# A change to a kernel

A Trainium2 kernel in raw Bass. Each change is traced through the code before it is run; then its result is given, and at the end why.

## The inputs

From the reference program:

~~~python
kernel_name = 'mk_adaln_ffn_d2_seqx_r8_82e8f0'
~~~

The reference program's inputs, by name, type and shape:

~~~text
x: float32 [8, 128, 512]
itok_B_0_7: int32 [8]
itok_B_3_7: int32 [8]
L0_cond_W: float32 [512, 512]
L0_cond_Wr: float32 [8, 512]
L0_cond_A: float32 [8, 16, 512]
L0_cond_B: float32 [8, 512, 16]
L0_ffn_qweight_gu: uint32 [64, 2752]
L0_ffn_qzeros_gu: uint32 [4, 344]
L0_ffn_scales_gu: float32 [4, 2752]
L0_ffn_g_idx_gu: int32 [512]
L0_ffn_qweight_down: uint32 [172, 512]
L0_ffn_qzeros_down: uint32 [10, 64]
L0_ffn_scales_down: float32 [10, 512]
L0_ffn_g_idx_down: int32 [1376]
L1_cond_weight: float32 [8, 512, 512]
L1_ffn_ln_w: float32 [512]
L1_ffn_gate_w: float32 [1792, 512]
L1_ffn_up_w: float32 [1792, 512]
L1_ffn_down_w: float32 [512, 1792]
~~~

## The kernel

This version passes the check below. Parts that the changes do not touch are left out, as marked.

~~~python
from contextlib import ExitStack
import concourse.bass as bass
import numpy as np
from concourse import mybir
F32 = mybir.dt.float32
F32R = mybir.dt.float32r
BF16 = mybir.dt.bfloat16
I32 = mybir.dt.int32
U32 = mybir.dt.uint32
U8 = mybir.dt.uint8
ALU = mybir.AluOpType
ACT = mybir.ActivationFunctionType
P = 128
NBATCH, SEQ, D = 8, 128, 512
T = NBATCH * SEQ
HALF = 512
NH = T // HALF
KD = D // P
E, R = 8, 16
# ... lines 20 to 22 left out
FT0 = -(-F0 // P)
G_GU, G_DN = D // GROUP, F0 // GROUP
F1 = 1792
FT1 = F1 // P
CH0 = (6, 5)
NPAIR = NBATCH // 2
D0_CHUNK = (4, 4, 3)
D1_UNITS = 8
D1_CHUNKS = KD * FT1 // D1_UNITS
EPS = 1e-5
# ... lines 33 to 38 stand in the diff
C_ID, C_IOTA, C_OGU, C_EPS, C_END = 0, P, P + E, P + E + FT0 * KD, P + E + FT0 * KD + 1
def need(eng, sem, value):
    if not isinstance(value, int) or value > 0:
        eng.wait_ge(sem, value)
def halves(ap):
    return ap.rearrange("p (h t) -> p h t", h=NH)
def build(nc, a, out):
    with ExitStack() as ctx:
        def sb(name, shape, dt):
            return ctx.enter_context(nc.sbuf_tensor(name, shape, dt))
        def sem(name):
            return ctx.enter_context(nc.semaphore(name))
        def region(kb, name, shape, dt):
            with ExitStack() as below:
                if kb:
                    below.enter_context(nc.sbuf_tensor(f"below_{name}", [P, int(kb * 256)], F32))
                return below.enter_context(nc.sbuf_tensor(name, shape, dt))
        dn_work = region(0, "dn_work", [P, 2 * KD * T], F32)
        act_hi = region(0, "act_hi", [P, KD, T], F32R)
        act_lo = region(16, "act_lo", [P, KD, T], F32R)
        h_hi = region(32, "h_hi", [P, YT + 4, T], F32R)
        h_lo = region(92, "h_lo", [P, YT + 4, T], F32R)
        ring_hi = region(152, "ring_hi", [P, 2, 1024], F32R)
        ring_lo = region(160, "ring_lo", [P, 2, 1024], F32R)
        raw = region(168, "raw", [P, 2, 1024], F32)
        sil = region(176, "sil", [P, 2, 1024], F32)
# ... lines 65 to 88 stand in the diff
        sh8 = shifts[:, 0:1].bitcast(U8)[:, 0:1]
        sh32 = shifts[:, 1:2]
        gidx = sb("gidx", [P, KD + FT0], I32)
# ... lines 92 to 96 left out
        st_b = sb("st_b", [P, 2, BLK], F32)
        ids = sb("ids", [P, NBATCH], I32)
        aid = sb("aid", [1, 3 * NBATCH], I32)
        aidf = sb("aidf", [1, 2 * NBATCH], F32)
# ... lines 101 to 134 left out
        ps = ctx.enter_context(nc.psum_tensor("ps", [P, 8, HALF], F32))
# ... lines 136 to 153 left out
        s_raw = {p: [sem(f"s_raw_{p}{s}") for s in range(2)] for p in ("gu0", "gu1")}
# ... lines 155 to 157 left out
        s_dnib, s_dzl, s_dzh, s_dn, s_wd = (sem(n) for n in ("s_dnib", "s_dzl", "s_dzh", "s_dn", "s_wd"))
        s_whi = sem("s_whi")
        s_wlo = sem("s_wlo")
        s_gate = sem("s_gate")
        s_ring = sem("s_ring")
        s_silu, s_hm, s_hhi, s_hlo = (sem(n) for n in ("s_silu", "s_hm", "s_hhi", "s_hlo"))
        s_res = sem("s_res")
        s_xr = sem("s_xr")
# ... lines 166 to 173 stand in the diff
        s_htwo = sem("s_htwo")
        s_half = sem("s_half")
        s_tz = {i: sem(f"s_tz{i}") for i in (1, 2, 3, 4)}
        s_sum = {i: sem(f"s_sum{i}") for i in (1, 2, 3, 4)}
# ... lines 178 to 182 left out
        s_ring1 = sem("s_ring1")
        s_fhi, s_flo = sem("s_fhi"), sem("s_flo")
# ... lines 185 to 191 stand in the diff
            return ad_at[b if b < 6 else b - 5]
# ... lines 193 to 199 stand in the diff
            return slice(P * q, P * q + P)
        def in_blocks(ap):
            return ap.rearrange("p b (k t) -> p b k t", k=2)
        def z_block(i):
            if i in (1, 2):
                return ze_hi[:, i - 1, :], ze_lo[:, i - 1, :]
            return zt_hi[:, Z_OF[i], :], zt_lo[:, Z_OF[i], :]
        def d0_unit(e):
            pr, c = divmod(e, len(D0_CHUNK))
            k0 = sum(D0_CHUNK[:c])
            return tab_dn[:, k0:k0 + D0_CHUNK[c], BLK * pr:BLK * pr + BLK]
        def d0_ring(ring, e):
            n = BLK * D0_CHUNK[e % len(D0_CHUNK)]
            return ring[:, (FT0 + e) % 2, 0:n].rearrange("p (k n) -> p k n", n=BLK)
        def h1_tile(low, high, i):
            return low[:, i, :] if i < 10 else high[:, i - 10, :]
        def h1_hi_tile(i):
# ... lines 217 to 227 stand in the diff
            def load_x(i):
                k, t = X_PIECES[i]
                sp.dma_start(res[:, k, t], a["xT"][:, k, t]).then_inc(s_x[i], 16)
            def load_w0(c):
                slot, n = W0_PIECES[c]
                sp.dma_start(raw[:, slot, n], a["w0T"][:, 2 * D * slot + n.start:2 * D * slot + n.stop]).then_inc(s_w0[c], 16)
            load_x(0)
            sp.dma_start(ab_raw[:, 0:512], a["aT"]).then_inc(s_ab, 16)
            load_x(1)
            sp.dma_start(wr[:, :, :], a["wrT"]).then_inc(s_wr, 16)
# ... lines 238 to 242 left out
            sp.dma_start(ab_raw[:, 512:1024], a["bT"]).then_inc(s_b, 16)
            def load_gu1(i, s):
                sp.dma_start(raw1[s][:, 0:4, :].rearrange("p b n -> p (b n)"),
                             a["gu1"][bass.ds(i, 1), :, :].rearrange("o p n -> (o p) n")).then_inc(s_raw["gu1"][s], 16)
# ... lines 247 to 250 left out
            sp.wait_ge(s_xlo, NX)
            sp.wait_ge(s_xhi, NX)
# ... lines 253 to 260 left out
            def load_qd(k):
                sp.dma_start(qd[:, k % 3, :], a["qw_dn"][k, :, :]).then_inc(s_qd[k % 3], 16)
            sp.wait_ge(s_y, KD)
            for k in range(3):
                load_qd(k)
            need(sp, s_wf, FT0)
            sp.dma_start(res[:, :, :], a["xT"]).then_inc(s_xr, 16)
            sp.wait_ge(s_aok, 1)
            rows = [sp.value_load(aid[0:1, 2 * NBATCH + b:2 * NBATCH + b + 1], min_val=0, max_val=NBATCH - 1)
                    for b in range(NBATCH)]
            def load_adapter(b):
                sp.dma_start(adapter(b)[2][:, :], a["w1T"][bass.ds(rows[b], 1), :, :].rearrange("o p n -> (o p) n")).then_inc(s_ad[b], 16)
            for k in range(3, FT0):
                sp.wait_ge(s_dn, k - 2)
                load_qd(k)
# ... lines 276 to 291 stand in the diff
            def load_d1(c):
                sp.dma_start(d1_raw[:, c % 2, :], a["d1"][c, :, :]).then_inc(s_dw[c % 2], 16)
            for c in range(D1_CHUNKS):
                raw_free(sp, Q["d1"] + (c if c > 1 else 0))
                load_d1(c)
            for m in range(KD - 1):
# ... lines 298 to 305 stand in the diff
            pool.dma_start(cst[:, :], a["cst"]).then_inc(s_cst, 16)
            pool.dma_start(gidx[:, :], a["gidx"]).then_inc(s_gi, 16)
            pool.dma_start(ids[:, :], a["ids"].partition_broadcast(P)).then_inc(s_id, 16)
            pool.dma_start(aid[:, 0:NBATCH], a["aids"].partition_broadcast(1)).then_inc(s_aid, 16)
# ... lines 310 to 318 left out
            def scales_gu(i, s):
# ... lines 320 to 322 left out
                for k in range(KD):
                    gather(raw[:, s, 256 * k:256 * k + 256], a["sc_gu"], idx_cur[:, s, k:k + 1], s_raw["gu0"][s])
            def tables_dn(first, last):
                for k in range(first, min(last, FT0)):
# ... lines 327 to 330 left out
            scales_gu(1, 1)
            pool.wait_ge(s_y, KD)
# ... lines 333 to 345 stand in the diff
                need(pool, s_sum[1], g + 1)
# ... lines 347 to 367 stand in the diff
                act.activation(dst, src, ACT.Copy).then_inc(done, 1)
            def x_hi(i):
                piece, k, t = X_SPLITS[i]
                act.wait_ge(s_x[piece], 16)
                hi(act_hi[:, k, t], res[:, k, t], s_xhi)
            def w0_hi_part(c):
                slot, n = W0_PIECES[c]
                act.wait_ge(s_w0[c], 16)
                hi(h_hi[:, slot, n], raw[:, slot, n], s_whi0)
            x_hi(0)
            act.wait_ge(s_ab, 16)
            hi(h_hi[:, 2, 0:512], ab_raw[:, 0:512], s_whi0)
# ... lines 380 to 390 left out
            act.activation(log_T.rearrange("e (h t) -> e h t", h=NH), ps[0:2 * E, 2:4, :], ACT.Copy).then_inc(s_logT, 1)
            act.wait_ge(s_hA, 1)
            act.wait_ge(s_wlo0, 4)
            act.activation(halves(hA_full), ps[:, 6:8, :], ACT.Copy).then_inc(s_hAc, 1)
# ... lines 395 to 407 left out
            def w_hi_dn(e):
                act.wait_ge(s_wd, (4, 8, FT0)[min(e, 2)])
                act.wait_ge(*((s_ring, Q["d0"] + e - 1) if e < 5 else (s_htwo, 2)))
                hi(d0_ring(ring_hi, e), d0_unit(e), s_whi)
            def silu(i, s, base):
                need(act, s_gate, i + base + 1)
                need(act, s_hlo, i + base - 1)
                act.activation(halves(sil[:, s, :]), ps[:, 4 * s:4 * s + 2, :], ACT.Silu).then_inc(s_silu, 1)
# ... lines 416 to 430 left out
            with loop(act, 1, FT0 // 2 - 1) as j:
                for s in range(2):
                    i = 2 * j + s
                    gu_step(i, s, 0, lambda: w_hi_gu(i + 2, s))
            gu_step(FT0 - 3, 0, 0, lambda: w_hi_gu(FT0 - 1, 0))
# ... lines 436 to 456 stand in the diff
            adapter_hi(4)
            act.wait_ge(s_cst, 16)
            act.activation(col[:, 3 * NBATCH:3 * NBATCH + 1], cst[:, C_EPS:C_EPS + 1], ACT.Sqrt)
            for hf in range(NH):
                for k in range(2, KD):
                    r_hi(k, slice(HALF * hf, HALF * hf + HALF), 2 * hf + k + 1)
                if hf == 0:
                    adapter_hi(5)
            def square(b):
                act.wait_ge(s_z, b + 1)
                need(act, s_zt, b - 3)
                act.activation(zn[:, b % 4, :], ps[:, z_bank(b), :], ACT.Square, accum_out=col[:, b:b + 1]).then_inc(s_sq, 1)
# ... lines 469 to 486 stand in the diff
                need(act, slot_free, value)
                hi(ring1_hi[s][:, :], raw1[s][:, 1:8, :].rearrange("p b n -> p (b n)"), s_whi)
            def snap_1(g, s):
                need(act, s_p[1], g + 1)
                need(act, s_hm0, g - 1)
                act.activation(snap[s][:, 0, :], ps[:, g_bank(s, 0), :], ACT.Copy).then_inc(s_s1, 1)
            def snap_2(g, s):
                need(act, s_p[6], g + 1)
                need(act, s_hm1, g - 1)
                act.activation(snap[s][:, 1, :], ps[:, g_bank(s, 0), :], ACT.Copy).then_inc(s_s2, 1)
            def snap_5(g, s):
                need(act, s_p[5], g + 1)
                need(act, s_hm1, g - 1)
                act.activation(snap[s][:, 2, :], ps[:, g_bank(s, 2), :], ACT.Copy).then_inc(s_s5, 1)
            def silu_0(g, s):
                need(act, s_c11, g + 1)
                act.activation(snap[s][:, 0, :], snap[s][:, 0, :], ACT.Silu).then_inc(s_silu0, 1)
            def silu_1(g, s):
                need(act, s_c12, g + 1)
                act.activation(snap[s][:, 1, :], snap[s][:, 1, :], ACT.Silu).then_inc(s_silu1, 1)
            def d1_w_hi(c):
                act.wait_ge(s_dw[c % 2], 16 * (c // 2 + 1))
                if c < 2:
# ... lines 510 to 547 stand in the diff
            silu_1(0, 0)
            snap_5(1, 1)
            w1_hi(2, 0, s_p[4], 1)
            snap_2(1, 1)
            silu_1(1, 1)
            def frame(g, s, weights):
                snap_1(g, s)
# ... lines 555 to 578 left out
        def _(dve):
# ... lines 580 to 584 left out
            def lo(dst, src, hi_part, done_sem):
                dve.tensor_tensor(dst, src, hi_part.bitcast(F32), ALU.subtract).then_inc(done_sem, 1)
# ... lines 587 to 616 left out
            dve.tensor_tensor(idx_gu[:, :, :], g_n[:, 0:KD].unsqueeze(1).to_broadcast([P, FT0, KD]),
                              cst[:, C_OGU:C_EPS].rearrange("p (i k) -> p i k", k=KD), ALU.add).then_inc(s_idx, 1)
# ... lines 619 to 624 left out
            dve.tensor_scalar(aid[:, 2 * NBATCH:3 * NBATCH], a_n, 0.0, float(NBATCH - 1), ALU.max, ALU.min).then_inc(s_aok, 1)
# ... lines 626 to 644 left out
            dve.tensor_tensor(L_w[:, 0:8], g3(L_mx)[:, :, 1], g3(L_mx)[:, :, 0], ALU.subtract).then_inc(s_gate_c, 1)
# ... lines 646 to 657 left out
            dve.tensor_copy(g_exp.rearrange("p (g r) -> p g r", r=R),
                            L_g1.unsqueeze(2).to_broadcast([P, NBATCH * E, R])).then_inc(s_gex, 1)
            dve.wait_ge(s_gTp, 1)
            dve.wait_ge(s_hAc, 1)
            dve.tensor_tensor(halves(hg_full), ps[:, 2:4, :], halves(hA_full), ALU.mult).then_inc(s_hg, 1)
# ... lines 663 to 674 left out
            def dequant_gu(i, s):
# ... lines 676 to 687 left out
                dve.scalar_tensor_tensor(out=n_gu, in0=nib_gu, scalar=1.0, in1=z_gu, op0=ALU.subtract,
                                         op1=ALU.subtract).then_inc(s_n, 1)
# ... lines 690 to 692 left out
            def dequant_dn(k):
# ... lines 694 to 706 left out
                dve.scalar_tensor_tensor(out=n_dn, in0=q, scalar=1.0, in1=z_dn, op0=ALU.subtract,
                                         op1=ALU.subtract).then_inc(s_dn, 1)
                dve.wait_ge(s_dn, k + 1)
# ... lines 710 to 721 left out
            def w_lo_dn(e):
                dve.wait_ge(s_whi, Q["d0"] + e + 1)
                lo(d0_ring(ring_lo, e), d0_unit(e), d0_ring(ring_hi, e), s_wlo)
# ... lines 725 to 736 left out
            with loop(dve, 1, FT0 // 2 - 1) as j:
                for s in range(2):
                    i = 2 * j + s
                    gu_step(i, s, 0, Q["gu0"], lambda: w_lo(i + 2, s, 1024))
                    dequant_gu(i + 3, 1 - s)
            dequant_dn(0)
            gu_step(FT0 - 3, 0, 0, Q["gu0"], lambda: w_lo(FT0 - 1, 0, 1024))
            for k in range(1, 4):
                dequant_dn(k)
            gu_step(FT0 - 2, 1, 0, Q["gu0"], lambda: w_lo_dn(0))
            for k in range(4, 7):
# ... lines 748 to 757 stand in the diff
            for k in range(8, FT0):
# ... lines 759 to 778 stand in the diff
                for m in range(2, KD):
                    dve.tensor_tensor(res[:, m, t], ps[:, 2 * (m - 2) + hf, :], res[:, m, t], ALU.add).then_inc(s_res, 1)
                for k in range(2, KD):
                    r_lo(k, t, 2 * hf + k + 1)
            def norm(b):
                dve.wait_ge(s_rt, b + 1)
                rstd = col[:, 2 * NBATCH + b:2 * NBATCH + b + 1]
                dve.reciprocal(rstd, col[:, NBATCH + b:NBATCH + b + 1]).then_inc(s_rc, 1)
# ... lines 787 to 822 stand in the diff
            def c_11(g, s):
                need(dve, s_p[2], g + 1)
                need(dve, s_s1, g + 1)
                dve.tensor_tensor(snap[s][:, 0, :], ps[:, g_bank(s, 1), :], snap[s][:, 0, :], ALU.add).then_inc(s_c11, 1)
            def c_12(g, s):
                need(dve, s_p[3], g + 1)
                need(dve, s_s2, g + 1)
                dve.tensor_tensor(snap[s][:, 1, :], ps[:, g_bank(s, 2), :], snap[s][:, 1, :], ALU.add).then_inc(s_c12, 1)
            def c_22(g, s):
                need(dve, s_p[7], g + 1)
                need(dve, s_s5, g + 1)
                dve.tensor_tensor(snap[s][:, 2, :], ps[:, g_bank(s, 0), :], snap[s][:, 2, :], ALU.add).then_inc(s_c22, 1)
            def h_half(g, hf):
                t = slice(HALF * hf, HALF * hf + HALF)
                if isinstance(g, int):
                    return h1_tile(h1_low, h1_high, g)[:, t]
                return h1_low[:, bass.ds(g, 1), t].rearrange("p o t -> p (o t)")
            def mul_0(g, s):
                need(dve, s_silu0, g + 1)
                need(dve, s_p[4], g + 1)
                dve.tensor_tensor(h_half(g, 0), snap[s][:, 0, :], ps[:, g_bank(s, 0), :], ALU.mult).then_inc(s_hm0, 1)
            def mul_1(g, s):
                need(dve, s_silu1, g + 1)
                need(dve, s_c22, g + 1)
# ... lines 847 to 887 stand in the diff
            c_22(0, 0)
            mul_1(0, 0)
            mul_0(0, 0)
            w1_lo(2, 0)
# ... lines 892 to 910 left out
            mul_0(FT1 - 1, 1)
# ... lines 912 to 914 left out
            for i in range(8, FT1):
# ... lines 916 to 920 left out
            d1_w_lo(5)
            d1_w_lo(6)
# ... lines 923 to 930 stand in the diff
                for hf in hfs:
                    t = slice(HALF * hf, HALF * hf + HALF)
                    pe.matmul(ps[:, bank + hf, :], w_hi, v_hi[:, t], start=first, stop=False)
                    pe.matmul(ps[:, bank + hf, :], w_hi, v_lo[:, t], start=False, stop=False)
                for hf in hfs:
                    t = slice(HALF * hf, HALF * hf + HALF)
                    ins = pe.matmul(ps[:, bank + hf, :], w_lo, v_hi[:, t], start=False, stop=last)
                return ins
# ... lines 939 to 944 left out
            def lora(m, bank):
                c = slice(P * m, P * m + P)
                mm3(bank, b_hi[:, c], b_lo[:, c], hg_hi, hg_lo, False, True).then_inc(s_y, 1)
# ... lines 948 to 988 left out
            def weights_ready(q):
                need(pe, s_whi, q + 1)
                need(pe, s_wlo, q + 1)
# ... lines 992 to 1015 left out
            for e in range(ND0):
                weights_ready(Q["d0"] + e)
                pr, c = divmod(e, len(D0_CHUNK))
                if e == ND0 - 1:
                    for hf in range(NH):
# ... lines 1021 to 1023 left out
                        ins.then_inc(s_half, 1)
                    break
                for k in range(D0_CHUNK[c]):
                    i = sum(D0_CHUNK[:c]) + k
                    if pr == 0:
                        pe.wait_ge(s_hhi, i + 1)
                        pe.wait_ge(s_hlo, i + 1)
                    for m in range(2):
                        ins = d0_tile(e, k, m, range(NH))
                    if pr == 1 and k % 2:
                        ins.then_inc(s_htwo, 1)
                if pr == 0:
                    ins.then_inc(s_ring, 1)
            def z_product(b):
# ... lines 1038 to 1045 stand in the diff
                for k in range(KD):
                    v_hi, v_lo = r_part(0, k)[:, t], r_part(1, k)[:, t]
                    pe.matmul(ps[:, bank, :], v_hi, w_hi[:, k, :], start=(k == 0), stop=False)
                    pe.matmul(ps[:, bank, :], v_hi, w_lo[:, k, :], start=False, stop=False)
                    ins = pe.matmul(ps[:, bank, :], v_lo, w_hi[:, k, :], start=False, stop=(k == KD - 1))
                ins.then_inc(s_z, 1)
            def turn(b):
                pe.wait_ge(s_zs, b + 1)
                for k in range(KD):
                    ins = pe.transpose(ps[:, z_bank(b), P * k:P * k + P], zn[:, b % 4, P * k:P * k + P], ident)
                ins.then_inc(s_zt, 1)
            def product(i, s, bank, first):
                z_hi, z_lo = z_block(i)
                for k in range(2):
                    w = slice(BLK * W_OF[i] + P * k, BLK * W_OF[i] + P * k + P)
                    t = slice(HALF * k, HALF * k + HALF)
                    pe.matmul(ps[:, bank, :], ring1_hi[s][:, w], z_hi[:, t], start=first and k == 0, stop=False, skip_group_check=True)
                    pe.matmul(ps[:, bank, :], ring1_hi[s][:, w], z_lo[:, t], start=False, stop=False, skip_group_check=True)
# ... lines 1064 to 1070 stand in the diff
                need(pe, s_c11, g - 1)
                product(2, s, g_bank(s, 1), True)
            def p_3(g, s):
# ... lines 1074 to 1083 left out
                product(6, s, g_bank(s, 0), False)
            def p_7(g, s):
                need(pe, s_s2, g + 1)
# ... lines 1087 to 1116 stand in the diff
            p_6(1, 1)
            p_3(1, 1)
            p_7(1, 1)
            with loop(pe, 1, FT1 // 2) as j:
# ... lines 1121 to 1127 left out
                    p_3(g, s)
                    p_7(g, s)
# ... lines 1130 to 1136 stand in the diff
                    p_4(FT1 - 1, 1)
                pe.wait_ge(s_fhi, k + 1)
                pe.wait_ge(s_flo, k + 1)
                for m in range(2):
                    u = 2 * k + m
                    if u % D1_UNITS == 0:
                        weights_ready(Q["d1"] + u // D1_UNITS)
                    if k == 0:
                        pe.wait_ge(*((s_hm0, FT1 - 1) if m else (s_c11, FT1 - 1)))
                    ins = d1_tile(u, k, 2 + 2 * m)
                    if u % D1_UNITS == D1_UNITS - 1:
                        ins.then_inc(s_ring1, 1)
            ins.then_inc(s_pair, 1)
            pe.wait_ge(s_c12, FT1)
            pe.wait_ge(s_hm0, FT1)
# ... lines 1152 to 1160 left out
            for hf in range(NH):
                for k in range(FT1):
                    ins = d1_tile(3 * FT1 + k, k, 0, [hf])
                ins.then_inc(s_half, 1)
def kernel(**inputs):
# ... lines 1166 to 1183 left out
    gu1 = np.stack([up1[0], gate1[0], gate1[1], up1[1]], axis=2)
    d1 = v["L1_ffn_down_w"].reshape(KD, P, FT1, P).transpose(0, 2, 3, 1)
    d1 = np.concatenate([d1[0:2].transpose(1, 0, 2, 3).reshape(-1, P, P), d1[2], d1[3]])
# ... lines 1187 to 1223 left out
~~~

## The check

Each version is built for the chip and then run in the instruction-level simulator with its race detector on. The run must end, and the outputs must be finite and agree with the reference within bounds. A version can fail by a data race, a semaphore race, a deadlock, NaN or inf, wrong values, a read of memory that it has not written, or a refusal by the build. The simulator fills memory that was never written with NaN and refuses most reads of bytes that still belong to an earlier tile.

## Change 1, to the kernel above

~~~diff
--- before.py
+++ after.py
@@ -33,6 +33,7 @@
 B_A11, B_A12, B_A22, B_S1, B_S2, B_S3, B_S4 = range(7)
 W_OF = {1: B_A11, 2: B_A12, 3: B_S4, 4: B_A22, 5: B_S1, 6: B_S2, 7: B_S3}
 Z_T1, Z_T2, Z_T3, Z_T4, Z_B22 = range(5)
+Z_BANK = (4, 7, 6, 2, 5, 0, 1, 3)
 Z_OF = {3: Z_B22, 4: Z_T4, 5: Z_T1, 6: Z_T2, 7: Z_T3}
 BLK = 2 * P
 YT = 11
@@ -65,24 +66,27 @@
         res = region(184, "res", [P, KD, T], F32)
         r_at = [region(kb, f"r_at{i}", [P, 2, 2, T], F32R) for i, kb in enumerate((168, 0))]
         ad_at = [(region(h, f"ad_hi{h}", [P, 2 * T], F32R), region(l, f"ad_lo{l}", [P, 2 * T], F32R), region(l, f"ad_raw{l}", [P, 2 * T], F32))
-                 for h, l in ((76, 136), (84, 144), (32, 92), (40, 100), (48, 108), (56, 116))]
+                 for h, l in ((76, 136), (84, 144), (32, 92), (40, 100), (48, 108), (56, 116), (64, 124))]
         zn = region(16, "zn", [P, 4, D], F32)
-        st_t = region(24, "st_t", [P, 2, 4, 2 * P], F32)
-        zt_hi = region(64, "zt_hi", [P, 5, 2 * HALF], F32R)
-        zt_lo = region(124, "zt_lo", [P, 5, 2 * HALF], F32R)
+        st_t = [region(kb, f"st_t{kb}", [P, 4, 2 * P], F32) for kb in (24, 28, 40, 44)]
+        zt_hi = region(72, "zt_hi", [P, 5, 2 * HALF], F32R)
+        zt_lo = region(132, "zt_lo", [P, 5, 2 * HALF], F32R)
         ze_hi = region(152, "ze_hi", [P, 2, 2 * HALF], F32R)
         ze_lo = region(160, "ze_lo", [P, 2, 2 * HALF], F32R)
-        raw1 = [region(kb, f"raw1_{i}", [P, 8, 2 * P], F32) for i, kb in enumerate((100, 108))]
-        ring1_hi = [region(kb, f"ring1_hi{i}", [P, 14 * P], F32R) for i, kb in enumerate((40, 84))]
-        ring1_lo = [region(kb, f"ring1_lo{i}", [P, 14 * P], F32R) for i, kb in enumerate((47, 144))]
-        snap = [region(kb, f"snap_{i}", [P, 3, HALF], F32) for i, kb in enumerate((92, 116))]
+        raw1 = [region(kb, f"raw1_{i}", [P, 8, 2 * P], F32) for i, kb in enumerate((92, 108))]
+        ring1_hi = [region(kb, f"ring1_hi{i}", [P, 14 * P], F32R) for i, kb in enumerate((48, 56))]
+        ring1_lo = [region(kb, f"ring1_lo{i}", [P, 14 * P], F32R) for i, kb in enumerate((100, 116))]
+        snap = [region(kb, f"snap_{i}", [P, 3, HALF], F32) for i, kb in enumerate((124, 64))]
+        pre_raw = [region(kb, f"pre_raw{i}", [P, 8, 2 * P], F32) for i, kb in enumerate((168, 176))]
+        pre_lo = [region(kb + 1, f"pre_lo{i}", [P, 14 * P], F32R) for i, kb in enumerate((168, 176))]
+        pre_hi = region(25, "pre_hi", [P, 14 * P], F32R)
         h1_low = region(0, "h1_low", [P, 10, T], F32)
         h1_high = region(168, "h1_high", [P, 4, T], F32)
         h1l_low = region(0, "h1l_low", [P, 10, T], F32R)
         h1l_high = region(168, "h1l_high", [P, 4, T], F32R)
-        h1_hi = [region(kb, f"h1_hi{kb}", [P, n, T], F32R) for kb, n in ((56, 2), (152, 4), (64, 5), (124, 3))]
-        d1_raw = region(100, "d1_raw", [P, 2, D1_UNITS * P], F32)
-        d1_ring = region(40, "d1_ring", [P, 2, 2, D1_UNITS * P], F32R)
+        h1_hi = [region(kb, f"h1_hi{kb}", [P, n, T], F32R) for kb, n in ((40, 2), (152, 4), (72, 5), (132, 3))]
+        d1_raw = region(92, "d1_raw", [P, 2, D1_UNITS * P], F32)
+        d1_ring = [region(kb, f"d1_ring{i}", [P, 2, D1_UNITS * P], F32R) for i, kb in enumerate((48, 100))]
         ctx.enter_context(nc.sbuf_tensor("arena", [P, 200 * 256], F32))
         cst = sb("cst", [P, C_END], F32)
         shifts = sb("shifts", [P, 2], U32)
@@ -166,8 +170,11 @@
         s_rhi, s_rlo, s_sq, s_rt, s_rc, s_zs, s_zt = (
             sem(n) for n in ("s_rhi", "s_rlo", "s_sq", "s_rt", "s_rc", "s_zs", "s_zt"))
         s_ocp = sem("s_ocp")
-        s_ehi, s_ohi, s_thi, s_elo, s_olo, s_tlo, s_tlp = (
-            sem(n) for n in ("s_ehi", "s_ohi", "s_thi", "s_elo", "s_olo", "s_tlo", "s_tlp"))
+        s_ehi, s_ohi, s_elo, s_olo = (sem(n) for n in ("s_ehi", "s_ohi", "s_elo", "s_olo"))
+        s_tha, s_thb, s_tla, s_tlp = (sem(n) for n in ("s_tha", "s_thb", "s_tla", "s_tlp"))
+        s_pre = [sem(f"s_pre{g}") for g in range(2)]
+        s_phi, s_plo, s_shi, s_slo = (sem(n) for n in ("s_phi", "s_plo", "s_shi", "s_slo"))
+        s_r1 = [sem(f"s_r1{g}") for g in range(2)]
         s_z = sem("s_z")
         s_ad = [sem(f"s_ad{b}") for b in range(NBATCH)]
         s_ahi, s_alo, s_alp = sem("s_ahi"), sem("s_alo"), sem("s_alp")
@@ -185,7 +192,7 @@
         s_pair, s_third, s_last = sem("s_pair"), sem("s_third"), sem("s_last")
         s_out = sem("s_out")
         ND0 = 2 * len(D0_CHUNK)
-        Q = {"gu0": 0, "d0": FT0, "gu1": FT0 + ND0, "d1": FT0 + ND0 + FT1}
+        Q = {"gu0": 0, "d0": FT0, "gu1": FT0 + ND0 - 2, "d1": FT0 + ND0 - 2 + FT1}
         def loop(eng, start, end):
             return nc.Fori(start, end, engines=[eng.engine], hint_back_edge=True)
         def adapter(b):
@@ -193,7 +200,7 @@
         def r_part(part, k):
             return r_at[k // 2][:, part, k % 2, :]
         def z_bank(b):
-            return (b + 4) % 8
+            return Z_BANK[b]
         def g_bank(s, x):
             return (4 + 3 * s + x) % 8
         def pair_cols(q):
@@ -217,11 +224,10 @@
             for t, first, n in ((h1_hi[0], 0, 2), (h1_hi[1], 2, 4), (h1_hi[2], 6, 5), (h1_hi[3], 11, 3)):
                 if first <= i < first + n:
                     return t[:, i - first, :]
-        def by_half(ap):
-            return ap.rearrange("p (q o t) -> p o q t", o=NH, t=SEQ)
         def raw_free(eng, q):
             need(eng, s_whi, q - 1)
             need(eng, s_wlo, q - 1)
+        kept = nc.dram_tensor("first_weights", (2, 2, P, 14 * P), F32).ap()
         block = ctx.enter_context(nc.Block())
         @block.sync
         def _(sp):
@@ -276,16 +282,41 @@
             sp.wait_ge(s_ring, FT0)
             for b in range(2):
                 load_adapter(b)
+            def load_pre(g):
+                sp.dma_start(pre_raw[g][:, 0:4, :].rearrange("p b n -> p (b n)"), a["gu1"][g, :, :]).then_inc(s_pre[g], 16)
+            def reload(g, part):
+                ring = (ring1_hi, ring1_lo)[part][g]
+                sp.dma_start(ring[:, :].bitcast(F32), kept[g, part, :, :]).then_inc(s_r1[g], 16)
+            sp.wait_ge(s_wlo, FT0)
+            load_pre(0)
+            sp.wait_ge(s_hhi, FT0)
+            sp.wait_ge(s_hlo, FT0)
+            load_pre(1)
+            for g in range(2):
+                sp.wait_ge(s_phi, g + 1)
+                sp.dma_start(kept[g, 0, :, :], pre_hi[:, :].bitcast(F32)).then_inc(s_shi, 16)
+                sp.wait_ge(s_plo, g + 1)
+                sp.dma_start(kept[g, 1, :, :], pre_lo[g][:, :].bitcast(F32)).then_inc(s_slo, 16)
             for b in range(2, 6):
                 sp.wait_ge(s_htwo, b - 1)
                 load_adapter(b)
-            for b in range(6, NBATCH):
-                sp.wait_ge(s_z, b - 4)
-                load_adapter(b)
-            for i in range(2):
-                sp.wait_ge(s_z, i + 4)
-                load_gu1(i, i)
-            with loop(sp, 1, FT1 // 2) as j:
+            sp.wait_ge(s_half, NH)
+            load_adapter(6)
+            sp.wait_ge(s_z, 3)
+            load_adapter(7)
+            sp.wait_ge(s_shi, 32)
+            sp.wait_ge(s_slo, 32)
+            sp.wait_ge(s_z, 4)
+            reload(0, 1)
+            sp.wait_ge(s_z, 5)
+            reload(0, 0)
+            sp.wait_ge(s_z, 6)
+            reload(1, 0)
+            reload(1, 1)
+            load_gu1(3, 1)
+            sp.wait_ge(s_z, 8)
+            load_gu1(2, 0)
+            with loop(sp, 2, FT1 // 2) as j:
                 for s in range(2):
                     raw_free(sp, 2 * j + s + Q["gu1"])
                     load_gu1(2 * j + s, s)
@@ -298,8 +329,9 @@
                 sp.wait_ge(s_res, 2 + KD + m + 1)
                 sp.dma_start(out[m, :, :], res[:, m, :]).then_inc(s_out, 16)
             for hf in range(NH):
+                t = slice(HALF * hf, HALF * hf + HALF)
                 sp.wait_ge(s_last, hf + 1)
-                sp.dma_start(by_half(out[KD - 1, :, :])[:, hf, :, :], by_half(res[:, KD - 1, :])[:, hf, :, :]).then_inc(s_out, 16)
+                sp.dma_start(out[KD - 1, :, t], res[:, KD - 1, t]).then_inc(s_out, 16)
             sp.wait_ge(s_out, 16 * (KD + 1))
         @block.gpsimd
         def _(pool):
@@ -333,13 +365,7 @@
             for i in range(2, FT0):
                 scales_gu(i, i % 2)
                 tables_dn(2 * (i - 2), 2 * (i - 1))
-            def adapter_lo(b):
-                pool.wait_ge(s_ahi, 2 * b + 2)
-                hi_, lo_, raw_ = adapter(b)
-                pool.tensor_tensor(lo_[:, T:2 * T], raw_[:, T:2 * T], hi_[:, T:2 * T].bitcast(F32), ALU.subtract).then_inc(s_alp, 1)
-            def sums(g, s):
-                need(pool, s_raw["gu1"][s], (g - s) * 8 + 16)
-                w = raw1[s]
+            def sums(g, w):
                 a21, a11, a12, a22, s1, s2, s3, s4 = (w[:, i, :] for i in (0, 1, 2, 3, 4, 5, 6, 7))
                 pool.tensor_tensor(s1, a21, a22, ALU.add).then_inc(s_sum[1], 1)
                 pool.tensor_tensor(s3, a11, a21, ALU.subtract).then_inc(s_sum[3], 1)
@@ -347,21 +373,27 @@
                 pool.tensor_tensor(s2, s1, a11, ALU.subtract).then_inc(s_sum[2], 1)
                 need(pool, s_sum[2], g + 1)
                 pool.tensor_tensor(s4, a12, s2, ALU.subtract).then_inc(s_sum[4], 1)
-            def t_lo(q):
-                pool.wait_ge(s_thi, q + 1)
+            def t_lo(q, first, last):
+                pool.wait_ge(s_thb, q + 1)
                 c = pair_cols(q)
-                pool.tensor_tensor(in_blocks(zt_lo[:, 0:4, :])[:, :, :, c], in_blocks(st_t[:, q % 2, :, :]),
-                                   in_blocks(zt_hi[:, 0:4, :].bitcast(F32))[:, :, :, c], ALU.subtract).then_inc(s_tlp, 1)
-            adapter_lo(6)
-            sums(0, 0)
-            adapter_lo(7)
-            t_lo(0)
-            sums(1, 1)
-            t_lo(1)
-            t_lo(2)
+                pool.tensor_tensor(in_blocks(zt_lo[:, first:last, :])[:, :, :, c], in_blocks(st_t[q][:, first:last, :]),
+                                   in_blocks(zt_hi[:, first:last, :].bitcast(F32))[:, :, :, c], ALU.subtract).then_inc(s_tlp, 1)
+            pool.wait_ge(s_wlo, Q["d0"] + 3)
+            for g in range(2):
+                pool.wait_ge(s_pre[g], 16)
+                sums(g, pre_raw[g])
+            pool.wait_ge(s_ahi, 16)
+            hi_, lo_, raw_ = adapter(7)
+            pool.tensor_tensor(lo_[:, T:2 * T], raw_[:, T:2 * T], hi_[:, T:2 * T].bitcast(F32), ALU.subtract).then_inc(s_alp, 1)
+            for q in range(2):
+                t_lo(q, 0, 4)
+            for q in range(2, NPAIR):
+                t_lo(q, 2, 4)
             with loop(pool, 1, FT1 // 2) as j:
                 for s in range(2):
-                    sums(2 * j + s, s)
+                    g = 2 * j + s
+                    need(pool, s_raw["gu1"][s], (g - s) * 8)
+                    sums(g, raw1[s])
         @block.scalar
         def _(act):
             def hi(dst, src, done):
@@ -436,21 +468,31 @@
             gu_step(FT0 - 2, 1, 0, lambda: w_hi_dn(0))
             gu_step(FT0 - 1, 0, 0, lambda: None)
             w_hi_dn(1)
-            def adapter_hi(b):
+            def adapter_hi(b, *parts):
                 act.wait_ge(s_ad[b], 16)
                 hi_, lo_, raw_ = adapter(b)
-                for part in range(2):
+                for part in parts or range(2):
                     hi(hi_[:, T * part:T * part + T], raw_[:, T * part:T * part + T], s_ahi)
             def r_hi(k, t, value):
                 act.wait_ge(s_res, value)
                 hi(r_part(0, k)[:, t], res[:, k, t], s_rhi)
+            def pre_split(g):
+                act.wait_ge(s_sum[3], g + 1)
+                act.wait_ge(s_sum[4], g + 1)
+                need(act, s_shi, 16 * g)
+                need(act, s_plo, g)
+                hi(pre_hi[:, :], pre_raw[g][:, 1:8, :].rearrange("p b n -> p (b n)"), s_phi)
             adapter_hi(0)
             w_hi_dn(2)
             adapter_hi(1)
             w_hi_dn(3)
+            act.wait_ge(s_dn, FT0)
+            pre_split(0)
+            pre_split(1)
+            w_hi_dn(4)
+            act.wait_ge(s_slo, 32)
             for k in range(2):
                 r_hi(k, slice(0, T), k + 1)
-            w_hi_dn(4)
             adapter_hi(2)
             w_hi_dn(5)
             adapter_hi(3)
@@ -469,18 +511,22 @@
                 act.wait_ge(s_sq, b + 1)
                 act.activation(col[:, NBATCH + b:NBATCH + b + 1], col[:, b:b + 1], ACT.Sqrt, bias=cst[:, C_EPS:C_EPS + 1], scale=1.0 / D).then_inc(s_rt, 1)
             def e_hi(q):
-                act.wait_ge(s_zt, 2 * q + 1)
-                hi(in_blocks(ze_hi[:, :, :])[:, :, :, pair_cols(q)], in_blocks(ps[:, z_bank(2 * q), :].rearrange("p (b n) -> p b n", b=2)), s_ehi)
+                act.wait_ge(s_zt, q + 1)
+                hi(in_blocks(ze_hi[:, :, :])[:, :, :, pair_cols(q)], in_blocks(ps[:, z_bank(q), :].rearrange("p (b n) -> p b n", b=2)), s_ehi)
             def o_hi(q):
-                act.wait_ge(s_zt, 2 * q + 2)
+                act.wait_ge(s_zt, NPAIR + q + 1)
                 need(act, s_tz[3], q - 1)
-                act.activation(st_b[:, q % 2, :], ps[:, z_bank(2 * q + 1), 0:BLK], ACT.Copy).then_inc(s_ocp, 1)
+                act.activation(st_b[:, q % 2, :], ps[:, z_bank(NPAIR + q), 0:BLK], ACT.Copy).then_inc(s_ocp, 1)
                 hi(in_blocks(zt_hi[:, Z_B22:Z_B22 + 1, :])[:, 0, :, pair_cols(q)],
-                   ps[:, z_bank(2 * q + 1), BLK:2 * BLK].rearrange("p (k t) -> p k t", k=2), s_ohi)
-            def t_hi(q):
+                   ps[:, z_bank(NPAIR + q), BLK:2 * BLK].rearrange("p (k t) -> p k t", k=2), s_ohi)
+            def t_hi_a(q):
+                act.wait_ge(s_tz[1], q + 1)
+                act.wait_ge(s_tz[2], q + 1)
+                hi(in_blocks(zt_hi[:, 0:2, :])[:, :, :, pair_cols(q)], in_blocks(st_t[q][:, 0:2, :]), s_tha)
+            def t_hi_b(q):
                 act.wait_ge(s_tz[3], q + 1)
                 act.wait_ge(s_tz[4], q + 1)
-                hi(in_blocks(zt_hi[:, 0:4, :])[:, :, :, pair_cols(q)], in_blocks(st_t[:, q % 2, :, :]), s_thi)
+                hi(in_blocks(zt_hi[:, 2:4, :])[:, :, :, pair_cols(q)], in_blocks(st_t[q][:, 2:4, :]), s_thb)
             def w1_hi(g, s, slot_free, value):
                 need(act, s_sum[3], g + 1)
                 need(act, s_sum[4], g + 1)
@@ -510,38 +556,42 @@
                     act.wait_ge(s_p[4], FT1 - 1)
                 else:
                     act.wait_ge(s_ring1, c - 1)
-                hi(d1_ring[:, c % 2, 0, :], d1_raw[:, c % 2, :], s_whi)
+                hi(d1_ring[c % 2][:, 0, :], d1_raw[:, c % 2, :], s_whi)
             def h_hi_1(i, slot_free):
                 act.wait_ge(s_hm0, i + 1)
                 act.wait_ge(s_hm1, i + 1)
                 act.wait_ge(slot_free, FT1)
                 hi(h1_hi_tile(i), h1_tile(h1_low, h1_high, i), s_fhi)
-            for b in range(3):
-                square(b)
+            square(0)
+            square(1)
+            adapter_hi(6)
+            square(2)
             e_hi(0)
+            square(3)
+            e_hi(1)
+            adapter_hi(7, 0)
+            square(4)
+            e_hi(2)
+            e_hi(3)
+            adapter_hi(7, 1)
+            square(5)
             o_hi(0)
-            adapter_hi(6)
-            square(3)
-            adapter_hi(7)
-            square(4)
-            t_hi(0)
-            e_hi(1)
+            square(6)
             o_hi(1)
-            square(5)
-            t_hi(1)
-            square(6)
-            e_hi(2)
+            t_hi_a(0)
+            t_hi_b(0)
+            square(7)
             o_hi(2)
-            w1_hi(0, 0, s_z, 5)
-            square(7)
-            e_hi(3)
+            t_hi_a(1)
+            t_hi_b(1)
+            snap_1(0, 0)
             o_hi(3)
-            w1_hi(1, 1, s_z, 7)
-            t_hi(2)
-            snap_1(0, 0)
-            t_hi(3)
+            t_hi_a(2)
+            t_hi_a(3)
+            t_hi_b(2)
+            t_hi_b(3)
+            snap_1(1, 1)
             silu_0(0, 0)
-            snap_1(1, 1)
             snap_5(0, 0)
             silu_0(1, 1)
             snap_2(0, 0)
@@ -748,10 +798,12 @@
                 dequant_dn(k)
             gu_step(FT0 - 1, 0, 0, Q["gu0"], lambda: dequant_dn(7))
             w_lo_dn(1)
-            def adapter_lo(b, n):
-                dve.wait_ge(s_ahi, 2 * b + n // T)
+            def adapter_lo(b, *parts):
                 hi_, lo_, raw_ = adapter(b)
-                lo(lo_[:, 0:n], raw_[:, 0:n], hi_[:, 0:n], s_alo)
+                for part in parts:
+                    t = slice(T * part, T * part + T)
+                    dve.wait_ge(s_ahi, 2 * b + part + 1)
+                    lo(lo_[:, t], raw_[:, t], hi_[:, t], s_alo)
             def r_lo(k, t, value):
                 dve.wait_ge(s_rhi, value)
                 lo(r_part(1, k)[:, t], res[:, k, t], r_part(0, k)[:, t], s_rlo)
@@ -759,20 +811,25 @@
                 dequant_dn(k)
             w_lo_dn(2)
             for b in range(2):
-                adapter_lo(b, 2 * T)
+                adapter_lo(b, 0, 1)
             w_lo_dn(3)
+            def pre_low(g):
+                dve.wait_ge(s_phi, g + 1)
+                lo(pre_lo[g][:, :], pre_raw[g][:, 1:8, :].rearrange("p b n -> p (b n)"), pre_hi[:, :], s_plo)
+            pre_low(0)
             dve.wait_ge(s_xr, 16)
             dve.wait_ge(s_ring, Q["d0"] + len(D0_CHUNK))
             for m in range(2):
                 t = res[:, m, :].rearrange("p (h t) -> p h t", h=NH)
                 dve.tensor_tensor(t, ps[:, 4 + 2 * m:6 + 2 * m, :], t, ALU.add).then_inc(s_res, 1)
+            pre_low(1)
+            w_lo_dn(4)
             for k in range(2):
                 r_lo(k, slice(0, T), k + 1)
-            w_lo_dn(4)
-            adapter_lo(2, 2 * T)
+            adapter_lo(2, 0, 1)
             w_lo_dn(5)
-            adapter_lo(3, 2 * T)
-            adapter_lo(4, 2 * T)
+            adapter_lo(3, 0, 1)
+            adapter_lo(4, 0, 1)
             for hf in range(NH):
                 t = slice(HALF * hf, HALF * hf + HALF)
                 dve.wait_ge(s_half, hf + 1)
@@ -787,36 +844,34 @@
                 dve.wait_ge(s_rc, b + 1)
                 dve.scalar_tensor_tensor(out=zn[:, b % 4, :], in0=ps[:, z_bank(b), :], scalar=rstd, in1=lnb[:, :],
                                          op0=ALU.mult, op1=ALU.mult).then_inc(s_zs, 1)
-            def t_sums(q):
+            def t_sums_a(q):
                 dve.wait_ge(s_ehi, q + 1)
+                dve.wait_ge(s_ocp, q + 1)
+                t1, t2 = st_t[q][:, Z_T1, :], st_t[q][:, Z_T2, :]
+                dve.tensor_tensor(t1, st_b[:, q % 2, :], ps[:, z_bank(q), 0:BLK], ALU.subtract).then_inc(s_tz[1], 1)
                 dve.wait_ge(s_ohi, q + 1)
-                if q > 1:
-                    dve.wait_ge(s_thi, q - 1)
-                    dve.wait_ge(s_tlp, q - 1)
-                even, odd = ps[:, z_bank(2 * q), :], ps[:, z_bank(2 * q + 1), :]
-                b11, b21 = even[:, 0:BLK], even[:, BLK:2 * BLK]
-                b12, b22 = st_b[:, q % 2, :], odd[:, BLK:2 * BLK]
-                t1, t2, t3, t4 = (st_t[:, q % 2, i, :] for i in (Z_T1, Z_T2, Z_T3, Z_T4))
-                dve.tensor_tensor(t1, b12, b11, ALU.subtract).then_inc(s_tz[1], 1)
                 dve.wait_ge(s_tz[1], q + 1)
-                dve.tensor_tensor(t2, b22, t1, ALU.subtract).then_inc(s_tz[2], 1)
-                dve.tensor_tensor(t3, b22, b12, ALU.subtract).then_inc(s_tz[3], 1)
+                dve.tensor_tensor(t2, ps[:, z_bank(NPAIR + q), BLK:2 * BLK], t1, ALU.subtract).then_inc(s_tz[2], 1)
+            def t_sums_b(q):
+                t2, t3, t4 = (st_t[q][:, i, :] for i in (Z_T2, Z_T3, Z_T4))
+                dve.tensor_tensor(t3, ps[:, z_bank(NPAIR + q), BLK:2 * BLK], st_b[:, q % 2, :], ALU.subtract).then_inc(s_tz[3], 1)
                 dve.wait_ge(s_tz[2], q + 1)
-                dve.tensor_tensor(t4, b21, t2, ALU.subtract).then_inc(s_tz[4], 1)
+                dve.tensor_tensor(t4, ps[:, z_bank(q), BLK:2 * BLK], t2, ALU.subtract).then_inc(s_tz[4], 1)
             def e_lo(q):
                 dve.wait_ge(s_ehi, q + 1)
                 c = pair_cols(q)
-                lo(in_blocks(ze_lo[:, :, :])[:, :, :, c], in_blocks(ps[:, z_bank(2 * q), :].rearrange("p (b n) -> p b n", b=2)),
+                lo(in_blocks(ze_lo[:, :, :])[:, :, :, c], in_blocks(ps[:, z_bank(q), :].rearrange("p (b n) -> p b n", b=2)),
                    in_blocks(ze_hi[:, :, :])[:, :, :, c], s_elo)
             def o_lo(q):
                 dve.wait_ge(s_ohi, q + 1)
                 c = pair_cols(q)
-                lo(in_blocks(zt_lo[:, Z_B22:Z_B22 + 1, :])[:, 0, :, c], ps[:, z_bank(2 * q + 1), BLK:2 * BLK].rearrange("p (k t) -> p k t", k=2),
+                lo(in_blocks(zt_lo[:, Z_B22:Z_B22 + 1, :])[:, 0, :, c],
+                   ps[:, z_bank(NPAIR + q), BLK:2 * BLK].rearrange("p (k t) -> p k t", k=2),
                    in_blocks(zt_hi[:, Z_B22:Z_B22 + 1, :])[:, 0, :, c], s_olo)
-            def t_lo(q):
-                dve.wait_ge(s_thi, q + 1)
+            def t_lo_a(q):
+                dve.wait_ge(s_tha, q + 1)
                 c = pair_cols(q)
-                lo(in_blocks(zt_lo[:, 0:4, :])[:, :, :, c], in_blocks(st_t[:, q % 2, :, :]), in_blocks(zt_hi[:, 0:4, :])[:, :, :, c], s_tlo)
+                lo(in_blocks(zt_lo[:, 0:2, :])[:, :, :, c], in_blocks(st_t[q][:, 0:2, :]), in_blocks(zt_hi[:, 0:2, :])[:, :, :, c], s_tla)
             def w1_lo(g, s):
                 need(dve, s_whi, g + Q["gu1"] + 1)
                 lo(ring1_lo[s][:, :], raw1[s][:, 1:8, :].rearrange("p b n -> p (b n)"), ring1_hi[s][:, :], s_wlo)
@@ -847,41 +902,46 @@
                 dve.tensor_tensor(h_half(g, 1), snap[s][:, 1, :], snap[s][:, 2, :], ALU.mult).then_inc(s_hm1, 1)
             def d1_w_lo(c):
                 dve.wait_ge(s_whi, Q["d1"] + c + 1)
-                lo(d1_ring[:, c % 2, 1, :], d1_raw[:, c % 2, :], d1_ring[:, c % 2, 0, :], s_wlo)
+                lo(d1_ring[c % 2][:, 1, :], d1_raw[:, c % 2, :], d1_ring[c % 2][:, 0, :], s_wlo)
             def h_lo_1(i):
                 dve.wait_ge(s_fhi, i + 1)
                 lo(h1_tile(h1l_low, h1l_high, i), h1_tile(h1_low, h1_high, i), h1_hi_tile(i), s_flo)
             def add_out(m, bank, ready, value):
                 dve.wait_ge(ready, value)
-                t = by_half(res[:, m, :])
-                dve.tensor_tensor(t, ps[:, bank:bank + 2, :].rearrange("p o (q t) -> p o q t", t=SEQ), t, ALU.add).then_inc(s_res, 1)
+                t = halves(res[:, m, :])
+                dve.tensor_tensor(t, ps[:, bank:bank + 2, :], t, ALU.add).then_inc(s_res, 1)
             dve.wait_ge(s_ln, 16)
+            adapter_lo(5, 0)
             norm(0)
+            adapter_lo(5, 1)
             norm(1)
-            adapter_lo(5, 2 * T)
+            adapter_lo(6, 0, 1)
             norm(2)
-            t_sums(0)
             e_lo(0)
+            norm(3)
+            e_lo(1)
+            adapter_lo(7, 0)
+            norm(4)
+            e_lo(2)
+            e_lo(3)
+            norm(5)
+            dve.wait_ge(s_shi, 32)
+            t_sums_a(0)
+            t_sums_b(0)
             o_lo(0)
-            adapter_lo(6, T)
-            norm(3)
-            norm(4)
-            adapter_lo(7, T)
-            t_sums(1)
-            e_lo(1)
+            norm(6)
+            t_sums_a(1)
+            t_sums_b(1)
             o_lo(1)
-            norm(5)
-            norm(6)
-            w1_lo(0, 0)
             norm(7)
-            t_sums(2)
-            for q in (2, 3):
-                e_lo(q)
+            t_sums_a(2)
+            t_sums_b(2)
             o_lo(2)
-            w1_lo(1, 1)
-            t_sums(3)
+            t_sums_a(3)
+            t_lo_a(2)
+            t_lo_a(3)
+            t_sums_b(3)
             o_lo(3)
-            t_lo(3)
             c_11(0, 0)
             c_11(1, 1)
             c_12(0, 0)
@@ -923,8 +983,8 @@
             add_out(2, 6, s_third, 1)
             for hf in range(NH):
                 dve.wait_ge(s_half, NH + hf + 1)
-                t = by_half(res[:, KD - 1, :])[:, hf, :, :]
-                dve.tensor_tensor(t, ps[:, hf, :].rearrange("p (q t) -> p q t", t=SEQ), t, ALU.add).then_inc(s_last, 1)
+                t = res[:, KD - 1, HALF * hf:HALF * hf + HALF]
+                dve.tensor_tensor(t, ps[:, hf, :], t, ALU.add).then_inc(s_last, 1)
         @block.tensor
         def _(pe):
             def mm3(bank, w_hi, w_lo, v_hi, v_lo, first, last, hfs=range(NH)):
@@ -1038,8 +1098,9 @@
                 pe.wait_ge(s_rhi, KD + b // 4 * 2)
                 pe.wait_ge(s_rlo, KD + b // 4 * 2)
                 pe.wait_ge(s_ahi, 2 * b + 2)
-                pe.wait_ge(s_alo, b + 1)
-                need(pe, s_alp, b - 5)
+                pe.wait_ge(s_alo, min(2 * b + 2, 2 * NBATCH - 1))
+                if b == NBATCH - 1:
+                    pe.wait_ge(s_alp, 1)
                 w_hi, w_lo = (t[:, :].rearrange("p (k n) -> p k n", n=D) for t in adapter(b)[0:2])
                 t = slice(SEQ * b, SEQ * b + SEQ)
                 bank = z_bank(b)
@@ -1064,7 +1125,10 @@
                     ins = pe.matmul(ps[:, bank, :], ring1_lo[s][:, w], z_hi[:, t], start=False, stop=k == 1, skip_group_check=True)
                 ins.then_inc(s_p[i], 1)
             def p_1(g, s):
-                weights_ready(g + Q["gu1"])
+                if isinstance(g, int) and g < 2:
+                    pe.wait_ge(s_r1[g], 32)
+                else:
+                    weights_ready(g + Q["gu1"])
                 need(pe, s_hm0, g - 1)
                 product(1, s, g_bank(s, 0), True)
             def p_2(g, s):
@@ -1087,30 +1151,35 @@
                 product(7, s, g_bank(s, 0), False)
             z_product(0)
             z_product(1)
-            z_product(2)
-            for q in range(NPAIR):
-                turn(2 * q)
-                turn(2 * q + 1)
-                for b in range(2 * q + 3, min(2 * q + 5, NBATCH)):
-                    z_product(b)
+            for b in range(2, NPAIR + 1):
+                z_product(b)
+                turn(b - 2)
+            turn(NPAIR - 1)
+            for b in range(NPAIR + 1, NBATCH):
+                z_product(b)
+                turn(b - 1)
             pe.wait_ge(s_ehi, NPAIR)
             pe.wait_ge(s_elo, NPAIR)
-            pe.wait_ge(s_olo, NPAIR - 2)
+            pe.wait_ge(s_tz[4], 1)
             p_1(0, 0)
+            pe.wait_ge(s_olo, 1)
             p_2(0, 0)
-            pe.wait_ge(s_tz[4], NPAIR - 1)
-            pe.wait_ge(s_ohi, NPAIR - 1)
-            pe.wait_ge(s_olo, NPAIR - 1)
+            turn(NBATCH - 1)
+            pe.wait_ge(s_tz[4], 2)
             p_1(1, 1)
+            pe.wait_ge(s_olo, 2)
             p_2(1, 1)
-            pe.wait_ge(s_ohi, NPAIR)
-            pe.wait_ge(s_olo, NPAIR)
-            pe.wait_ge(s_thi, NPAIR)
-            pe.wait_ge(s_tlp, NPAIR - 1)
-            pe.wait_ge(s_tlo, 1)
+            pe.wait_ge(s_tz[4], 3)
+            pe.wait_ge(s_olo, 3)
+            pe.wait_ge(s_tha, NPAIR)
+            pe.wait_ge(s_tla, 2)
+            pe.wait_ge(s_tlp, 2)
             p_5(0, 0)
             p_6(0, 0)
+            pe.wait_ge(s_olo, NPAIR)
             p_3(0, 0)
+            pe.wait_ge(s_thb, NPAIR)
+            pe.wait_ge(s_tlp, NPAIR)
             p_7(0, 0)
             p_5(1, 1)
             p_4(0, 0)
@@ -1130,7 +1199,7 @@
             def d1_tile(u, k, bank, hfs=range(NH)):
                 c, i = divmod(u, D1_UNITS)
                 w = slice(P * i, P * i + P)
-                return mm3(bank, d1_ring[:, c % 2, 0, w], d1_ring[:, c % 2, 1, w], h1_hi_tile(k), h1_tile(h1l_low, h1l_high, k),
+                return mm3(bank, d1_ring[c % 2][:, 0, w], d1_ring[c % 2][:, 1, w], h1_hi_tile(k), h1_tile(h1l_low, h1l_high, k),
                            k == 0, k == FT1 - 1, hfs)
             for k in range(FT1):
                 if k == 1:
~~~

### Trace

1. Hunks in order.
 - Constants: `Z_BANK` is a new permutation of the eight PSUM banks.
 - Regions: a seventh `ad_at` pair (64,124); `st_t` becomes four 4 KiB tiles at 24, 28, 40, 44; `zt_*`, `raw1`, `ring1_*`, `snap`, `h1_hi`, `d1_raw`, `d1_ring` move; `pre_raw`, `pre_lo`, `pre_hi` are new.
 - Semaphores: `s_thi`/`s_tlo` become `s_tha`, `s_thb`, `s_tla`; `s_pre`, `s_phi`, `s_plo`, `s_shi`, `s_slo`, `s_r1` are new. `Q["gu1"]` and `Q["d1"]` drop by 2.
 - `kept` is a DRAM scratch tensor.
 - SP: load, store and reload of the first two weight sets.
 - Pool: sums on `pre_raw`, adapter 7's half, `t_lo`.
 - ACT, DVE, PE: reordered z phase. Output uses contiguous halves.

2. Quota of `s_whi`. `Q["gu1"] = FT0+ND0-2 = 15` with FT0=11, ND0=6. Units 0..16 come from gu0 and d0; the first main `w1_hi` is g=2, giving increment 18. `weights_ready(17)` for g=2 asks 18: agrees. d1 starts at 15+14=29, and increments before it are 17+12=29. Agrees. `raw_free(sp, 2j+s+15)` for g=4 asks `s_whi>=18`, the g=2 increment: `raw1[0]` is free then. Agrees.

3. `s_raw["gu1"]` in Pool: g=2, s=0 asks (2-0)*8=16, the first load into slot 0. g=3, s=1 asks 16. g=4 asks 32. Agrees. `s_sum` counts continue from 2 for the pre sets, and the Pool loop starts at 1.

4. `ad_at[b if b < 6 else b - 5]`: b=6 gives 1, b=7 gives 2. The line `return ad_at[...]` lies in context, unchanged. Does the seventh entry (index 6) get used? By this index, no: b=6 → index 1 (84,144) and b=7 → index 2 (32,92). But is that context line within the hunk's unchanged part? The hunk `@@ -185,7 +192,7` ends at `def adapter(b):`, and the next begins after the return; so the return is unchanged. Seven entries exist: 0:(76,136), 1:(84,144), 2:(32,92), 3:(40,100), 4:(48,108), 5:(56,116), 6:(64,124). With `b < 6` the indices 0..5 are used, then 6→1 and 7→2. The map was valid before and is still valid as indices; entry 6 is unused.

5. Does adapter 6 at index 1 overwrite live data? Adapter 1 lives in (84,144). SP issues `load_adapter(6)` after `s_half >= NH`, i.e. end of d0. The load writes raw at 144..152, where adapter 1's lo sits (`ad_lo144` and `ad_raw144` share bytes). Adapter 1 is read by `z_product(1)`, whose lines are `w_hi, w_lo = ... adapter(b)[0:2]` and which runs after `s_rhi >= KD` and, in PE's program order, after all d0. `s_half >= NH` is incremented by d0's last unit, before any z product. So the DMA into 144..152 can be issued before PE has read `ad_lo` of adapter 1. The former code waited `s_z >= b - 4`, which for b=6 is 2: exactly the product of adapter 1.

6. Question: could the left-out or unchanged line make b=6 use index 6? With `b if b < 6 else b - 5`, 6-5=1. The new SP gates are `s_half` for 6 and `s_z >= 3` for 7. With b=7→index 2, `s_z>=3` is the product of adapter 2: consistent with b - 5 for 7, and `b < 7` would give 7-5=2. For b=6, a gate on `s_half` alone fits the fresh place (64,124), former `h_hi` and `h_lo` bytes. The index line is printed once, between two hunks, as unchanged text, at old line 192 and new line 199.7. Order of the earlier pre section. SP loads `pre_raw[0]` (168..176) after `s_wlo >= 11` and `pre_raw[1]` (176..184) after `s_hhi` and `s_hlo` reach 11, so `raw` and `sil` are finished. Pool sums after `s_wlo >= 14`, which DVE reaches with `w_lo_dn(2)`, after ACT's `w_hi_dn(2)`. ACT's `pre_split(0)` comes after `w_hi_dn(3)`, and DVE's `pre_low(0)` after `w_lo_dn(3)`. `pre_split(1)` asks `s_shi >= 16` and `s_plo >= 1`; both follow set 0. `pre_low(1)` sits behind the residual add, which asks `s_ring >= 14`, reached by units 0..2. No cycle appears. ACT then waits `s_slo >= 32` before `r_hi`, and so before `r_hi` and the `r_lo` behind it write over 168..184, so the stores have read those bytes.

8. Back to adapter 1. Does any other wait order SP's load with `z_product(1)`? SP's predecessors are `s_shi`-side stores issued on `s_phi`/`s_plo`, `s_htwo >= 4` and `s_half >= 2`; none counts a z product. On PE, `z_product(1)` waits `s_rhi`, `s_rlo`, `s_ahi >= 4`, `s_alo >= 4`; none involves `s_ad[6]`. Indeed `z_product(1)` follows d0's last unit in PE's program order, so the PE read falls after the DMA may start. Both touch 144..152: the DMA writes them and LDWEIGHTS-side matmul operands read them. Here nothing makes SP wait for that read before it issues the DMA.

9. A second overlap follows. `zt_hi` now spans 72..92 with block `Z_B22` at 88..92, and `ad_hi84` spans 84..92. With adapter 6 there, `o_hi(0)` after `s_zt >= 5` (turn 4, issued after `z_product(5)`) writes 88..92, while `z_product(6)` or its issue may still be reading adapter 6. `o_hi(0)` sits after `square(5)`, needing only `s_z >= 6`, not 7. `zt_lo` block 4 at 148..152 meets `ad_lo144` the same way through `o_lo(0)`. So the layout and the gates both expect adapter 6 at (64,124), and the index sends it to (84,144).

10. Remaining places. Reload of `ring1_lo[0]` at 100..107 waits `s_z >= 4` (adapter 3's lo at 100), and `ring1_hi[0]` at 48 waits 5 (adapter 4); `ring1_hi[1]` at 56 and `ring1_lo[1]` at 116 wait 6. These close. `s_alo` totals 15 with adapter 7's second half on Pool; `min(2b+2, 15)` agrees. `st_t` at 40 and 44 is written by `t_sums_a(2)` after `norm(7)`, past the product of adapter 3.

11. Weighing: the build has no visible objection, and no deadlock was found. The unordered DMA write over adapter 1's low part against `z_product(1)` exists on every schedule and comes first; wrong values would follow if nothing reported it. The forecast is a data race on SBUF bytes 144..152 KiB.

Verdict before the run: it fails with a data race (chance of passing: 4 in 100).

### Result

The version failed with a data race.

~~~text
RaceCondition: Single-core race (core 0)
WRITE(ad_raw144) without proper synchronization with prior op READ(ad_lo144) which is PE instruction #993, but this WRITE is only synchronized with PE instructions through #979. The current op is SDMA packets on HWDGE queue of SP (qSPDynamicHW) engines 0,1,2,3,4,5,6,7,8,9,10,11,12,13,14,15 (#57 on engine 0).
Prior Instruction I-2727 :  PE Matmult out=[dt.float32@ps_set+3584:[[4096, 128], [1, 512]]] in=[dt.float32r@ad_lo144_set:[[2048, 128], [1, 512]], dt.float32r@r_at0_set+128:[[4096, 128], [1, 128]]] start_tensor_calc=False stop_tensor_calc=False tile_size=(128, 128) tile_position=(0, 0) 
Current Instruction I-250 :  SP DMACopy out=[dt.float32@ad_raw144_set:[[2048, 128], [1, 2048]], R64[SP_bcreg0_lo:SP_bcreg0_hi]] in=[dt.float32@in_w1T_set:R[SP_tmp_248][[2048, 128], [1, 2048]], R64[SP_bcreg0_lo:SP_bcreg0_hi]] queue=qSPDynamicHW mode=Copy oob_is_err=True cce_op=AluOpType.bypass single_packet=False ant_dge_precooked=True  update:S[s_ad6]+=16
~~~

## Trying a fix

Steps 5 and 8 found it. `ad_raw144` is the destination of the copy that raises `s_ad6`, and `ad_lo144` is adapter 1's low part, still read by PE #993; SP's load is ordered only through #979. Step 9's overlap with `zt_hi` has the same root: `adapter(6)` takes index 1, not new index 6.

~~~diff
--- before.py
+++ after.py
@@ -197,5 +197,5 @@
             return nc.Fori(start, end, engines=[eng.engine], hint_back_edge=True)
         def adapter(b):
-            return ad_at[b if b < 6 else b - 5]
+            return ad_at[b if b < 7 else b - 5]
         def r_part(part, k):
             return r_at[k // 2][:, part, k % 2, :]
~~~

Adapter 6 moves to 64..72 and 124..132, `h_hi` and `h_lo` bytes that `s_half` at NH frees. It clears `zt_hi` from 72 and `zt_lo` from 132, and `snap` reuses its bytes after all z products. Adapter 7 keeps index 2 behind `s_z` at 3. No count or space total changes. The risk is a second fault in the large reordering, in the DRAM reloads or in bytes held by left-out regions; the printed gates for these appear to close. Chance of passing: 84 in 100.

The patched version passed the check.

The pass confirms that selecting index 6 closes the reported race, for the simulator only, since the patched version was not run on a chip. The patch cures the fault: adapter 6 gets bytes of its own, adapter 7 keeps index 2, and no wait is added. It gives up nothing of the change. `ad_at` is indexed only in `adapter(b)` among the printed lines, so no other printed place needs mending.

## Why change 1 failed

The rule comes from the code: a load gate must cover the last reader of the bytes that the index selects. Before the change, `sp.wait_ge(s_z, b - 4)` asked 2 for b=6 and so protected adapter 1's product. A run on a chip could go wrong too: the Trainium skill's overview calls unsynced concurrent access to the same memory a real hazard, and DMA and TensorE run independently.

The trace in hindsight. The forecast was right; step 5 decided it, and step 8 confirmed that no other wait orders the load. Step 3's counts hold: `(g - s) * 8` gives 16 for g=2 and g=3, and 32 for g=4. In step 6, "new line 199.7" is line 199 with the number of step 7 run on to it. The text from "Order of the earlier pre section" is step 7, and its `s_wlo` of 14 holds too, as units 0..2 after 11. Step 8 is false in "LDWEIGHTS-side matmul operands": in `pe.matmul(ps[:, bank, :], v_hi, w_lo[:, k, :], start=False, stop=False)` the adapter is the moving operand and `v_hi` the stationary one; the race is the same. Step 9's second overlap is absent from the patched version, where adapter 6 is off those bytes. Step 10 is false where it has `t_sums_a(2)` write `st_t` at both 40 and 44: that call writes only `st_t[2]` at 40, and `t_sums_a(3)` writes `st_t[3]` at 44. Both come after `norm(7)`, so the ordering it concludes holds. The pass bears out, for the simulator, what steps 7 and 10 say about cycles and reload gates.

To carry over. When a change adds a buffer to a list and loosens the load gate to match, check that the unchanged index expression really selects the new entry, and which reader the old gate waited for.
